# A change to a kernel

A Trainium2 kernel in raw Bass. Each change is traced through the code before it is run; then its result is given, and at the end why.

## The inputs

The reference program's inputs, by name, type and shape:

~~~text
x: float32 [64, 32, 512]
itok_Bx16_0_63: int32 [64, 16]
itok_B_207_1644: int32 [64]
itok_B_0_7: int32 [64]
itok_B_0_23: int32 [64]
itok_B_4_50: int32 [64]
L0_cond_Wq: float32 [4096, 512]
L0_cond_Wk: float32 [1024, 512]
L0_cond_Wv: float32 [1024, 512]
L0_cond_Wo: float32 [512, 4096]
L0_cond_q_norm_w: float32 [128]
L0_cond_k_norm_w: float32 [128]
L0_cond_k_cache: float32 [64, 32, 8, 128]
L0_cond_v_cache: float32 [64, 32, 8, 128]
L1_cond_W: float32 [512, 512]
L1_cond_Wr: float32 [8, 512]
L1_cond_A: float32 [8, 16, 512]
L1_cond_B: float32 [8, 512, 16]
L2_cond_W: float32 [512, 512]
L2_cond_b: float32 [512]
L2_cond_lora_As: float32 [32, 512, 16]
L2_cond_lora_Bs: float32 [32, 16, 512]
L3_cond_A: float32 [64, 512, 16]
L3_cond_B: float32 [64, 16, 512]
~~~

## The kernel

This version passes the check below. Parts that the changes do not touch are left out, as marked.

~~~python
from contextlib import ExitStack
import numpy as np
import concourse.bass as bass
from concourse import mybir
from concourse.alu_op_type import AluOpType as ALU
ACT = mybir.ActivationFunctionType
AX = mybir.AxisListType
F32 = mybir.dt.float32
F32R = mybir.dt.float32r
I32 = mybir.dt.int32
U32 = mybir.dt.uint32
P = 128
B, S, D = 64, 32, 512
DC = D // P
TOK = B * S
TB = P // S
NT = TOK // P
HQ, HK, HD = 32, 8, 128
REP = HQ // HK
NPP, PSIZE, PAGES = 16, 32, 64
L = NPP * PSIZE
KEYS = L + S
KC = L // P
ROWS = REP * S
QUARTER = 4
SLICE = 512
NQ, NK, NV = HQ * HD // SLICE, HK * HD // SLICE, HK * HD // SLICE
NSL = NQ + NK + NV
HS = SLICE // HD
SLOTS = NPP + 2
O_BYTES = 2 * HK * ROWS * 4
# ... lines 32 to 34 left out
HALF = HD // 2
SCALE = float(HD) ** -0.5
# ... lines 37 to 43 left out
ER = E * R1
LOWS = TB * R2
# ... lines 46 to 51 left out
def at_least(engine, sem, value):
    if not (isinstance(value, int) and value <= 0):
        engine.wait_ge(sem, value)
# ... lines 55 to 58 left out
def decoder(nc, x_t, x_rows, w_qkv, wo_t, q_norm_w, k_norm_w, inv_freq, k_pages, v_rows, block_table, seqlens,
            lang, slot2, slot3, w1_t, wr_a_t, b1_rows, w2_t, bias2, a2_rows, b2_rows, b3_rows, a3_rows, out):
    with ExitStack() as whole:
        def sem(name):
            return whole.enter_context(nc.semaphore(name))
        ident = whole.enter_context(nc.sbuf_tensor("ident", [P, P], F32))
        wo_start = nc.sbuf_base
        wo_early = whole.enter_context(nc.sbuf_tensor("wo_early", [P, WO_EARLY, D], F32))
# ... lines 67 to 71 left out
        q_dram = nc.dram_tensor("q_spill", (B, HD, HQ * S), F32, kind="Internal").ap()
        k_dram = nc.dram_tensor("k_spill", (B, HD, HK * S), F32, kind="Internal").ap()
        v_dram = nc.dram_tensor("v_spill", (TOK, HK * HD), F32, kind="Internal").ap()
        o_dram = nc.dram_tensor("o_spill", (B, HD, HQ * S), F32, kind="Internal").ap()
        with nc.Block() as block, ExitStack() as ctx:
            def sb(name, shape, dt=F32):
                return ctx.enter_context(nc.sbuf_tensor(name, shape, dt))
            q_start = nc.sbuf_base
            q_t = sb("q_t", [P, 2, HK, ROWS])
            k_start = nc.sbuf_base
            k_t = sb("k_t", [P, 2, SLOTS, HK, PSIZE])
            v_start = nc.sbuf_base
            v_c = sb("v_c", [P, 2, KC, HK * HD])
            v_row = sb("v_row", [P, 2, KC], I32)
            seq_f = sb("seq_f", [P, B])
            pages = sb("pages", [P, B * NPP], I32)
            page_row = sb("page_row", [P, B * KC], I32)
# ... lines 89 to 106 left out
            def name_values(b, par):
                nc.gpsimd.tensor_add(v_row[:, par], page_row[:, bass.ds(b * KC, KC)],
                                     in_page_i[:, :].broadcast_to([P, KC])).then_inc(v_named, 1)
            def gather_values(pool, par, c):
                pool.indirect_dma_start(
                    out=v_c[:, par, c], out_offset=None, in_=v_rows[:, :],
# ... lines 113 to 115 left out
            def after(name, shape, halves=""):
                at, n = place[0], int(np.prod(shape[1:])) * 4
                place[0] = at + n
                whole_one = nc.alloc_sbuf_tensor_at(name, shape, F32, offset=at)
                return (whole_one, nc.alloc_sbuf_tensor_at(halves, shape, F32R, offset=at)) if halves else whole_one
# ... lines 121 to 135 left out
            assert place[0] <= v_start + KC * HK * HD * 4
# ... lines 137 to 143 left out
            def split_upper(act, t, c):
                act.wait_ge(raw_in[c], 16 * t + 16)
                nc.scalar.activation(o_hi[:, c % 2].rearrange("p h (b s) -> p b h s", s=S),
                                     raw[:, c % 2].rearrange("p (b h s) -> p b h s", b=TB, s=S), ACT.Copy)\
# ... lines 148 to 168 left out
            projected, copied = project(nc, block, sem, ident, *tables, q_t, k_t, v_c, v_named, wo_early, wo_start, stored, loads, x_t, w_qkv, q_norm_w, k_norm_w,
                    inv_freq, block_table, seqlens, q_dram, k_dram, v_dram)
            own_summed = attend(nc, block, sem, projected, copied, ident, *tables, q_t, k_t, v_c, qk_in, v_in, v_named, wo_early, wo_in, lo_early, hi_early,
# ... lines 172 to 175 left out
            finish(nc, block, sem, own_summed, ident, wo_early, wo_in, lo_early, hi_early, early_split, o_stored, buffers, q_start, early_bytes,
                   raw_in, x_rows_in, w_small_in, load_chunk, load_x, load_weights, split_upper, split_lower, lang, slot2, slot3, a2_rows, b2_rows, b3_rows, a3_rows, out)
def project(nc, block, sem, ident, seq_f, pages, page_row, in_page_i, key_index, q_t, k_t, v_c, v_named, wo_early, wo_start, stored, loads,
# ... lines 179 to 181 left out
    KIND = ["q" if i < NQ else "k" if i < NQ + NK else "v" for i in ORDER]
    TILES = NSL * NT
    GROUPS = NT // QUARTER
    QKS = (NQ + NK) * NT
    assert KIND[0] == KIND[-1] == "v" and "v" not in KIND[1:-1]
    with ExitStack() as ctx:
        def sb(name, shape, dt=F32):
            return ctx.enter_context(nc.sbuf_tensor(name, shape, dt))
# ... lines 190 to 198 left out
        v_flat = v_c[:, :, :, :].rearrange("p i c n -> p (i c n)")
# ... lines 200 to 203 left out
        seq_i = part(k_halves[0], X_RAW + HALF, [P, B], I32)
        pos = part(k_halves[0], X_RAW + HALF + B, [P, NT])
        in_page = part(k_halves[0], X_RAW + HALF + B + NT, [P, 1])
        smalls = X_RAW + HALF + B + NT + 1
# ... lines 208 to 210 left out
        part_s = part(k_halves[1], 2 * DC * SLICE, [P, HS, HD])
        norm_q = part(k_halves[0], smalls + 1 + 6 * HS, [P, HD])
        norm_k = part(k_halves[0], smalls + 1 + 6 * HS + HD, [P, HD])
        tabs = [part(v_flat, i * NT * HD, [P, NT, HD]) for i in range(4)]
        straight, crossed = {"q": tabs[0], "k": tabs[1]}, {"q": tabs[2], "k": tabs[3]}
        part_c = part(q_t[:, 0].rearrange("p g n -> p (g n)"), 0, [P, 2, HS, HD])
        roped = part(q_t[:, 1].rearrange("p g n -> p (g n)"), 0, [P, 2, HS, HD])
# ... lines 218 to 223 left out
        squares = sb("squares", [P, 2, HS, HD])
        normed = sb("normed", [P, 2, HS, HD])
# ... lines 226 to 229 left out
        cos, sin = straight["k"][:, :, HALF:HD], crossed["k"][:, :, HALF:HD]
        acc = [ctx.enter_context(nc.psum_tensor(f"acc{i}", [P, SLICE], F32)) for i in range(MM_BANKS)]
        flip = [ctx.enter_context(nc.psum_tensor(f"flip{i}", [P, SLICE], F32)) for i in range(2)]
# ... lines 233 to 237 left out
        def piece(k):
            lo, hi = PIECES[k]
            q = lo // QUARTER
            return slice(lo * P, hi * P), q, slice((lo - q * QUARTER) * P, (hi - q * QUARTER) * P)
# ... lines 242 to 291 left out
        def _(sp):
            half = QUARTER * P // 2
            sp.dma_start(x_raw[:, 0, :, 0:half], x_t[0][:, :, 0:half]).then_inc(x_first, 16)
            for c in range(DC):
                sp.dma_start(w_raw[:, 0, c], w_qkv[ORDER[0]][:, c]).then_inc(w_first[c], 16)
            sp.dma_start(x_raw[:, 0, :, half:2 * half], x_t[0][:, :, half:2 * half]).then_inc(x_in[0], 16)
# ... lines 298 to 321 left out
            def store(s, g):
                buf, i = stage[:, g % 2], ORDER[s]
                last = (s * GROUPS + g + 1) * QUARTER
                if KIND[s] == "v":
                    sp.wait_ge(staged_v, v_before(last))
                    at = (i - NQ - NK) * SLICE
                    dst = v_dram[g * QUARTER * P:(g + 1) * QUARTER * P, at:at + SLICE]
                    sp.dma_start(dst.rearrange("(t p) n -> p t n", p=P),
                                 buf.rearrange("p (t n) -> p t n", n=SLICE)).then_inc(stored[g % 2], 16)
                else:
                    sp.wait_ge(staged_qk, qk_before(last))
                    to, at = (q_dram, i * HS * S) if KIND[s] == "q" else (k_dram, (i - NQ) * HS * S)
                    dst = to[g * QUARTER * TB:(g + 1) * QUARTER * TB, :, at:at + HS * S]
# ... lines 335 to 343 left out
        def _(pool):
# ... lines 345 to 359 left out
            def split(s, c):
                par = s % 2
                if c == 0:
                    w_landed(pool, s)
                    at_least(pool, mm_done, NT * (s - 1))
# ... lines 365 to 368 left out
            def table(to, trig, w, done):
                nc.gpsimd.tensor_mul(to, trig[:, :, :], w.unsqueeze(1).broadcast_to([P, NT, HALF])).then_inc(done, 1)
            def key_table(k):
# ... lines 372 to 375 left out
                to, trig, w = ((straight["k"][:, :, 0:HALF], cos, norm_k[:, 0:HALF]),
                               (cos, cos, norm_k[:, HALF:HD]),
                               (crossed["k"][:, :, 0:HALF], sin, minus_norm[:, 1]),
                               (sin, sin, norm_k[:, 0:HALF]))[k]
                table(to, trig, w, tables_k)
# ... lines 381 to 386 left out
            table(crossed["q"][:, :, HALF:HD], sin, norm_q[:, 0:HALF], crossed_q_done)
# ... lines 388 to 390 left out
            def cross(n):
# ... lines 392 to 395 left out
                at_least(pool, roped_done, m - 1)
                cr = crossed[kind(n)]
                for lo, hi in ((0, HALF), (HALF, 0)):
                    last = nc.gpsimd.tensor_mul(
                        part_c[:, i, :, lo:lo + HALF], normed[:, i, :, hi:hi + HALF],
                        cr[:, t, lo:lo + HALF].unsqueeze(1).broadcast_to([P, HS, HALF]))
                last.then_inc(crossed_done, 1)
# ... lines 403 to 414 left out
            for par in range(2):
                for c in range(KC):
                    gather_values(pool, par, c)
        @block.scalar
        def _(act):
            def upper(k):
# ... lines 421 to 425 left out
                nc.scalar.activation(x_hi[:, :, cols], x_raw[:, q % 2, :, raw], ACT.Copy).then_inc(x_hi_done, 1)
# ... lines 427 to 429 left out
            def wait_stage(n):
                if n % QUARTER == 0:
                    g = group_of(n)
                    at_least(act, stored[g % 2], 16 * (g // 2))
# ... lines 434 to 436 left out
            def stage_turned(n):
                act.wait_ge(flipped, qk_before(n) + 1)
                wait_stage(n)
                nc.scalar.activation(stage_of(n).rearrange("p (b h s) -> p b h s", h=HS, s=S),
                                     flip[n % 2][:, :].rearrange("p (h b s) -> p b h s", h=HS, s=S), ACT.Copy)\
                    .then_inc(staged_qk, 1)
            def stage_values(n):
                act.wait_ge(mm_done, n + 1)
                wait_stage(n)
                nc.scalar.activation(stage_of(n), acc_of(n)[:, :], ACT.Copy).then_inc(staged_v, 1)
            def drain(n):
                m, i = qk_before(n), n % 2
                act.wait_ge(summed, m + 1)
                nc.scalar.activation(rms[:, i], sumsq[:, i], ACT.Sqrt, bias=eps[:, 0:1], scale=1.0 / HD)\
                    .then_inc(rooted, 1)
                act.wait_ge(rstd_done, m + 1)
                at_least(act, roped_done, m - 1)
                for h in range(HS):
                    last = nc.scalar.activation(normed[:, i, h], acc_of(n)[:, h * HD:(h + 1) * HD], ACT.Copy,
                                                scale=rstd[:, i, h:h + 1])
                last.then_inc(drained, 1)
            def square(n):
                act.wait_ge(mm_done, n + 1)
                nc.scalar.activation(squares[:, n % 2], acc_of(n)[:, :].rearrange("p (h d) -> p h d", d=HD),
                                     ACT.Square).then_inc(squared, 1)
            upper(0)
            for c in range(DC):
                act.wait_ge(w_first[c], 16)
                nc.scalar.activation(w_hi[:, 0, c], w_raw[:, 0, c], ACT.Copy).then_inc(w_hi_done, 1)
# ... lines 466 to 481 left out
        def _(dve):
# ... lines 483 to 504 left out
            for i in range(TB):
                q = slice(PSIZE * i, PSIZE * (i + 1))
                last = nc.vector.tensor_scalar(pos[q, :], seq_f[q, i::TB], in_page[q, 0:1], None, ALU.add)
            link(last)
# ... lines 509 to 525 left out
            for i, norm in enumerate((norm_q, norm_k)):
                nc.vector.tensor_scalar(minus_norm[:, i], norm[:, HALF:HD], -1.0, None, ALU.mult).then_inc(minus_done, 1)
            for i in range(TB):
                q = slice(PSIZE * i, PSIZE * (i + 1))
                nc.vector.tensor_scalar(page_row[q, :].rearrange("p (b c) -> p b c", c=KC),
                                        pages[q, :].rearrange("p (b c i) -> p b c i", c=KC, i=TB)[:, :, :, i],
# ... lines 532 to 535 left out
            for half in (slice(0, HALF), slice(HALF, HD)):
                nc.vector.tensor_tensor(straight["q"][:, :, half], cos, norm_q[:, half].unsqueeze(1).broadcast_to([P, NT, HALF]),
                                        ALU.mult).then_inc(straight_q_done, 1)
            dve.wait_ge(straight_q_done, 2)
            def go_straight(n):
# ... lines 541 to 543 left out
                at_least(dve, roped_done, m)
                dve.wait_ge(drained, m + 1)
                nc.vector.tensor_tensor(part_s[:, :, :], normed[:, i],
                                        straight[kind(n)][:, t].unsqueeze(1).broadcast_to([P, HS, HD]),
# ... lines 548 to 552 left out
            def add(n):
# ... lines 554 to 556 left out
                at_least(dve, flipped, m - 1)
# ... lines 558 to 572 left out
        def _(pe):
            pe.wait_ge(ident_done, 2)
            def first_tile():
                toks, bank = slice(0, P), acc_of(0)[:, :]
                pe.wait_ge(x_hi_done, 1)
                for c in range(DC):
                    pe.wait_ge(w_hi_done, c + 1)
                    pe.matmul(bank, x_hi[:, c, toks], w_hi[:, 0, c], start=c == 0, stop=False)
                pe.wait_ge(x_split, 1)
                for c in range(DC):
                    pe.matmul(bank, x_lo[:, c, toks], w_hi[:, 0, c], start=False, stop=False)
                pe.wait_ge(first_split, DC)
                for c in range(DC):
                    last = pe.matmul(bank, x_hi[:, c, toks], w_lo[:, 0, c], start=False, stop=c == DC - 1)
                last.then_inc(mm_done, 1)
            def multiply(n):
                s, t = n // NT, n % NT
                if t == 0:
                    split_wait(pe, s)
                if s == 0 and t in dict(PIECES):
                    pe.wait_ge(x_split, [lo for lo, _ in PIECES].index(t) + 1)
                if is_qk(n - MM_BANKS):
                    pe.wait_ge(drained, qk_before(n - MM_BANKS) + 1)
                elif n >= MM_BANKS:
                    pe.wait_ge(staged_v, v_before(n - MM_BANKS) + 1)
                bank, toks = acc_of(n)[:, :], slice(t * P, (t + 1) * P)
                for c in range(DC):
                    pe.matmul(bank, x_hi[:, c, toks], w_hi[:, s % 2, c], start=c == 0, stop=False)
                    pe.matmul(bank, x_hi[:, c, toks], w_lo[:, s % 2, c], start=False, stop=False)
                    last = pe.matmul(bank, x_lo[:, c, toks], w_hi[:, s % 2, c], start=False, stop=c == DC - 1)
                last.then_inc(mm_done, 1)
            def turn(n):
                m, i = qk_before(n), n % 2
                pe.wait_ge(roped_done, m + 1)
                at_least(pe, staged_qk, m - 1)
                for h in range(HS):
                    last = pe.transpose(flip[i][:, h * P:(h + 1) * P], roped[:, i, h], ident[:, :])
                last.then_inc(flipped, 1)
            first_tile()
            for n in range(1, TILES):
                multiply(n)
                if is_qk(n - 3):
                    turn(n - 3)
        return mm_done, staged_v
def attend(nc, block, sem, projected, copied, ident, seq_f, pages, page_row, in_page_i, key_index, q_t, k_t, v_c, qk_in, v_in, v_named, wo_early,
           wo_in, lo_early, hi_early, hi_early_done, early_split, stored, o_stored, loads, load_chunk, load_first, load_late, split_upper,
           split_lower, wo_t, v_dram, o_dram):
    UNITS = 2 * HK
    PAIRS = B // 2
    BANK = 512
    CUT = 9
    LOW = 2
    QUAD = P // S
    QUADS = HK // QUAD
    SLOTS_P = QUAD
    LAG = 3
    with ExitStack() as ctx:
        def sb(name, shape, dt=F32):
            return ctx.enter_context(nc.sbuf_tensor(name, shape, dt))
        def ps(name, shape):
            return ctx.enter_context(nc.psum_tensor(name, shape, F32))
        v_own = sb("v_own", [P, 2, HK * HD])
        mask = sb("mask", [P, 2, KEYS])
        probs = sb("probs", [P, SLOTS_P, KEYS])
        own = sb("own", [P, 2, QUAD, S])
# ... lines 638 to 644 stand in the diff
        pt_a = [ps(f"pt_a{i}", [P, BANK]) for i in range(2)]
        pt_b = [ps(f"pt_b{i}", [P, BANK]) for i in range(2)]
        o_banks = [ps(f"o_bank{i}", [P, BANK]) for i in range(2)]
        def own_of(n):
            return own[:, n // QUAD % 2].rearrange("p u s -> p (u s)")
        def is_last(n):
            return n % QUAD == QUAD - 1
        assert nc.sbuf_base <= hi_start(nc)
# ... lines 653 to 658 stand in the diff
        masked = sem("masked")
        weighed = sem("weighed")
        inverted = sem("inverted")
        normed = sem("weights_normed")
        turned = sem("weights_turned")
        pt_a_out = sem("pt_a_out")
        pt_b_out = sem("pt_b_out")
        summed = sem("values_summed")
        own_summed = sem("own_values_summed")
        o_out = sem("o_out")
        QK_DMAS = 2 + NPP
        WO_WITH = [range(0, 0), range(0, 2 * HS, HS), range(2 * HS, 4 * HS, HS), range(4 * HS, WO_EARLY, HS)]
        def over_pairs(engine, emit, tail):
            for p in range(PAIRS):
                emit(p, p == 0)
            tail(PAIRS)
# ... lines 675 to 681 stand in the diff
                    sp.dma_start(to, src).then_inc(v_own_in[par], 16)
            def store(b, par):
                sp.wait_ge(o_out, b * QUADS + QUADS)
                sp.dma_start(o_dram[bass.ds(b, 1)].rearrange("b d n -> (b d) n"),
                             o_t[:, par].rearrange("p g n -> p (g n)")).then_inc(o_stored[par], 16)
            def emit(p):
                for par in range(2):
                    b = p * 2 + par
                    early = isinstance(b, int)
                    if not (early and b < 2):
                        sp.wait_ge(scored, (b - 1) * HK)
                        load_keys(sp, b, par)
                        load_queries(sp, b, par)
                    load_v_own(b, par)
                    if early:
                        for h in WO_WITH[b]:
                            sp.dma_start(wo_early[:, h:h + HS], wo_t[:, h:h + HS, :]).then_inc(wo_in, 16)
                    if not (early and b < 2):
                        store(b - 2, par)
            for i in range(2):
                sp.wait_ge(stored[i], 16 * NSL * (NT // QUARTER) // 2)
            sp.wait_ge(own_cleared, 2)
            emit(0)
            emit(1)
            with sp.Fori(2, PAIRS) as p:
                emit(p)
            sp.wait_ge(scored, (B - 1) * HK)
            load_late(sp)
            sp.wait_ge(scored, B * HK)
            for par in range(2):
                sp.wait_ge(o_stored[par], 16 * TB // 2)
            for c in range(2):
                load_chunk(sp, 0, c)
            store(B - 2, 0)
            load_first(sp)
            sp.wait_ge(summed, (B - 1) * HK)
            store(B - 1, 1)
        @block.gpsimd
        def _(pool):
            pool.wait_ge(projected, NSL * NT)
            for par in range(2):
                nc.gpsimd.memset(v_own[:, par], 0.0).then_inc(own_cleared, 1)
            def split_weights(h):
                pool.wait_ge(wo_in, 16 * (WO_EARLY // HS))
                nc.gpsimd.tensor_copy(hi_early[:, h], wo_early[:, h]).then_inc(hi_early_done, 1)
                pool.wait_ge(hi_early_done, h + 1)
                nc.gpsimd.tensor_sub(lo_early[:, h], wo_early[:, h], hi_early[:, h].bitcast(F32)).then_inc(early_split, 1)
            def emit(p):
                for par in range(2):
                    b = p * 2 + par
                    pool.wait_ge(summed, (b - 1) * HK)
                    name_values(b, par)
                    pool.wait_ge(v_named, b + 1)
                    for c in range(KC):
                        at_least(pool, summed, (b - 1) * HK + c)
                        gather_values(pool, par, c)
                    if SPLIT_FROM <= b < SPLIT_FROM + HI_EARLY:
                        split_weights(b - SPLIT_FROM)
            for p in range(1, PAIRS):
                emit(p)
        @block.scalar
        def _(act):
# ... lines 744 to 781 stand in the diff
            def pt_evacuate(n, i):
                dve.wait_ge(turned, n + 1)
                at_least(dve, summed, n - 1)
                nc.vector.tensor_copy(p_t[:, i, 0:LOW].rearrange("p c n -> p (c n)"), pt_a[i][:, 0:LOW * ROWS])\
                    .then_inc(pt_a_out, 1)
            def invert(n, i):
                dve.wait_ge(weighed, n + 1)
                nc.vector.reciprocal(inv_sum[:, i:i + 1], row_sum[:, i:i + 1]).then_inc(inverted, 1)
            def normalise(j):
                inverse = inv_sum[:, j % 2:j % 2 + 1]
                nc.vector.tensor_scalar(own[:, j // QUAD % 2, j % QUAD], probs[:, j % SLOTS_P, L:KEYS], inverse, None, ALU.mult)\
                    .then_inc(normed, 1)
                nc.vector.tensor_scalar(probs[:, j % SLOTS_P, 0:L], probs[:, j % SLOTS_P, 0:L], inverse, None, ALU.mult)\
                    .then_inc(normed, 1)
            def emit(p, first):
                if first:
                    dve.wait_ge(projected, NSL * NT)
                    nc.vector.memset(mask[:, :, L:KEYS], 0.0).then_inc(own_unmasked, 1)
                    dve.wait_ge(own_unmasked, 1)
                for j in range(UNITS):
                    n = p * UNITS + j
                    par, g, i = j // HK, j % HK, j % 2
                    if g == 0:
                        b = p * 2 + par
                        nc.vector.tensor_scalar(mask[:, par, 0:L], key_index[:, :], seq_f[:, bass.ds(b, 1)], NEG,
                                                ALU.is_ge, ALU.mult).then_inc(masked_in, 1)
                        dve.wait_ge(masked_in, b + 1)
                    at_least(dve, turned, n - SLOTS_P + 1)
                    dve.wait_ge(scored, n + 1)
                    nc.vector.tensor_tensor_reduce(out=probs[:, j % SLOTS_P], in0=s_run, in1=mask[:, par], scale=-SCALE,
                                                   scalar=3.0e38, op0=ALU.add, op1=ALU.min,
                                                   accum_out=neg_max[:, i:i + 1]).then_inc(masked, 1)
                    if n >= LAG:
                        pt_evacuate(n - LAG, (n - LAG) % 2)
                    if n >= 1:
                        invert(n - 1, 1 - i)
                        dve.wait_ge(inverted, n)
                        normalise((j - 1) % UNITS)
            def tail(p):
                n = p * UNITS
                pt_evacuate(n - 3, (n - 3) % 2)
                invert(n - 1, 1)
                dve.wait_ge(inverted, n)
                normalise(UNITS - 1)
                for m in (n - 2, n - 1):
                    pt_evacuate(m, m % 2)
                for c in range(2):
                    split_lower(dve, 0, c)
            over_pairs(dve, emit, tail)
        @block.tensor
        def _(pe):
            def score(n, p, j):
                par, g = j // HK, j % HK
                if g == 0:
                    pe.wait_ge(qk_in[par], 16 * QK_DMAS * (p + 1))
                at_least(pe, masked, n)
                if n == 0:
                    pe.wait_ge(copied, NV * NT - 2)
                for columns, slots in ((slice(BANK - CUT * PSIZE, BANK), slice(0, CUT)),
                                       (slice(BANK, BANK - CUT * PSIZE + KEYS), slice(CUT, NPP + 1))):
                    last = pe.matmul(s_bank[:, columns].rearrange("p (s t) -> p s t", t=PSIZE), q_t[:, par, g],
                                     k_t[:, par, slots, g], start=True, stop=True)
                last.then_inc(scored, 1)
            def weigh_values(n):
# ... lines 846 to 869 stand in the diff
                at_least(pe, pt_a_out, n - 1)
                at_least(pe, pt_b_out, n - 1)
                if n == 0:
                    pe.wait_ge(copied, NV * NT)
                pe.wait_ge(normed, 2 * n + 2)
                for c in range(KC):
                    bank, at = (pt_a, c) if c < LOW else (pt_b, c - LOW)
# ... lines 877 to 882 stand in the diff
            def emit(p, first):
                for j in range(UNITS):
                    n = p * UNITS + j
# ... lines 886 to 893 stand in the diff
                n = p * UNITS
                weigh_values(n - 4)
                turn(n - 2)
                weigh_values(n - 3)
# ... lines 898 to 904 stand in the diff
           raw_in, x_rows_in, w_small_in, load_chunk, load_x, load_weights, split_upper, split_lower, lang, slot2, slot3, a2_rows, b2_rows, b3_rows, a3_rows, out):
    GATE_STEPS = 10
    assert R2 == R3
    with ExitStack() as ctx:
        def sb(name, shape, dt=F32):
            return ctx.enter_context(nc.sbuf_tensor(name, shape, dt))
        def ps(name, shape):
            return ctx.enter_context(nc.psum_tensor(name, shape, F32))
        raw, wo_late, lo_late, w1, w1_lo, o_hi, o_lo, o_split, wr_a, b1, b1_lo, bias, x1, up2, up2_lo, down2 = buffers
        assert nc.sbuf_base == early_start
        sb("early_buffers", [P, early_bytes // 4])
        hi_late = sb("hi_late", [P, HQ - HI_EARLY, D], F32R)
        w2_at = nc.sbuf_base
        w2 = sb("w2", [P, DC, D])
        w2_lo = nc.alloc_sbuf_tensor_at("w2_lo", [P, DC, D], F32R, offset=w2_at)
        w1_hi = sb("w1_hi", [P, DC, D], F32R)
        w2_hi = sb("w2_hi", [P, DC, D], F32R)
        ends = [o_start(nc) + i * D * 4 for i in range(4)]
        x = nc.alloc_sbuf_tensor_at("x", [P, D], F32, offset=ends[0])
        x_t = nc.alloc_sbuf_tensor_at("x_t", [P, DC, P], F32, offset=ends[1])
        xt_hi = nc.alloc_sbuf_tensor_at("xt_hi", [P, DC, P], F32R, offset=ends[2])
        xt_lo = nc.alloc_sbuf_tensor_at("xt_lo", [P, DC, P], F32R, offset=ends[3])
        low = sb("low", [P, ER])
        low_halves = sb("low_halves", [P, 2 * ER], F32R)
        low_t = sb("low_t", [P, 2, P], F32R)
        b1_hi = sb("b1_hi", [ER, D], F32R)
        up3_at = nc.sbuf_base
        up3 = sb("up3", [2 * LOWS, D])
        up3_lo = nc.alloc_sbuf_tensor_at("up3_lo", [2 * LOWS, D], F32R, offset=up3_at)
        up2_hi = sb("up2_hi", [2 * LOWS, D], F32R)
        up3_hi = sb("up3_hi", [2 * LOWS, D], F32R)
        ups = ((up2, up2_hi, up2_lo), (up3, up3_hi, up3_lo))
        down3 = sb("down3", [P, TB, DC, R3])
        own2 = sb("own2", [P, TB, R2])
        own3 = sb("own3", [P, TB, R3])
        lang_i = sb("lang_i", [P, NT], I32)
        lang_f = sb("lang_f", [P, NT])
        expert_i = sb("expert_i", [P, E], I32)
        expert = sb("expert", [P, E])
        slots = sb("slots", [1, NT, 2, TB], I32)
        logits = sb("logits", [P, E])
        lang_bias = sb("lang_bias", [P, E])
        highest = sb("highest", [P, 1])
        top = sb("top", [P, E])
        top_i = sb("top_i", [P, E], U32)
        top_f = sb("top_f", [P, E])
        gap = sb("gap", [P, 1])
        ratio = sb("ratio", [P, 1])
        denom = sb("denom", [P, 1])
        gate = sb("gate", [P, 2])
        gates1 = sb("gates1", [P, E])
        gates = sb("gates", [P, E])
        assert nc.sbuf_base <= hi_start(nc)
# ... lines 958 to 993 left out
            return sum(i <= k for i in pieces)
        DVE_PIECES = [k for k in PIECES if k not in POOL_PIECES]
        @block.sync
        def _(sp):
            def follow_chunk(t, c):
                at_least(sp, o_split, t * NCH + c - 1)
                load_chunk(sp, t, c)
            def gather(t, i, wait):
                rows_d, rows_u = (a2_rows, b3_rows)[i], (b2_rows, a3_rows)[i]
                down, up = (down2, down3)[i], ups[i][0]
                _, slot = nc.values_load_multi_w_load_instructions(
                    slots[0:1, bass.ds(t, 1), i].rearrange("o t a -> o (t a)"), engines=[mybir.EngineType.SP],
                    min_val=0, max_val=rows_d.shape[0] - 1, skip_runtime_bounds_check_because="slots name adapters")
                if wait:
                    sp.wait_ge(wide_done, (t - 1) * LAYERS + 2 + i)
                for a in range(TB):
                    sp.dma_start(down[:, a].rearrange("p c r -> p (c r)"),
                                 rows_d[bass.ds(slot[a], 1)].rearrange("s p n -> (s p) n")).then_inc(down_in[i], 16)
                    for first in (0, LOWS):
                        sp.dma_start(up[first + R2 * a:first + R2 * (a + 1), :],
                                     rows_u[bass.ds(slot[a], 1)].rearrange("s r n -> (s r) n")).then_inc(up_in[i], 16)
            def store(t):
                sp.wait_ge(x4_done, t + 1)
                sp.dma_start(out[bass.ds(t * P, P), :], x[:, :]).then_inc(out_stored, 16)
            for i, ids in enumerate((slot2, slot3)):
                sp.dma_start(slots[0:1, :, i], ids.rearrange("(o t a) -> o t a", o=1, a=TB)).then_inc(slots_in, 16)
            sp.dma_start(lang_i[:, :], lang).then_inc(lang_in, 16)
            follow_chunk(0, 2)
            follow_chunk(0, 3)
            load_weights(sp, w2)
            sp.wait_ge(slots_in, 16 * 2)
            gather(0, 0, False)
            gather(0, 1, False)
            for par in range(2):
                sp.wait_ge(o_stored[par], 16 * (B // 2))
            for c in range(NCH - 1):
                follow_chunk(1, c)
            def follow(t, ahead):
                follow_chunk(t + 1, NCH - 1)
                if ahead:
                    follow_chunk(t + 2, 0)
                sp.wait_ge(x2_done, t + 1)
                load_x(sp, t + 1)
                if ahead:
                    follow_chunk(t + 2, 1)
                gather(t + 1, 0, True)
                if ahead:
                    follow_chunk(t + 2, 2)
                store(t)
                gather(t + 1, 1, True)
            with sp.Fori(0, NT - 2) as t:
                follow(t, True)
            follow(NT - 2, False)
            store(NT - 1)
# ... lines 1048 to 1054 stand in the diff
            pool.wait_ge(own_set, 2)
            for own, scale in ((own2, LORA_SCALING), (own3, 1.0)):
                for a in range(TB):
                    nc.gpsimd.memset(own[S * a:S * (a + 1), a, :], scale).then_inc(own_set, 1)
            pool.wait_ge(own_set, 2 + 2 * TB)
            for k in POOL_PIECES:
                pool.wait_ge(wo_hi_done, k - FIRST_PIECE + 1)
                low_half, whole_piece, high_half = wo_lower(k)
                nc.gpsimd.tensor_sub(low_half, whole_piece, high_half).then_inc(wo_split_pool, 1)
            def add_bias(t):
                pool.wait_ge(x_turned, t * LAYERS + 2)
                nc.gpsimd.tensor_add(x[:, :], x[:, :], bias[:, :]).then_inc(x2b_done, 1)
            def lower_up(t, i):
                up, up_hi, up_lo = ups[i]
                pool.wait_ge(up_hi_done[i], t + 1)
                nc.gpsimd.tensor_sub(up_lo[:, :], up[:, :], up_hi[:, :].bitcast(F32)).then_inc(up_split[i], 1)
            pool.wait_ge(w_hi_done, 1)
            nc.gpsimd.tensor_sub(w1_lo[:, :, :], w1[:, :, :], w1_hi[:, :, :].bitcast(F32)).then_inc(w_lo_done, 1)
            pool.wait_ge(w_hi_done, 2)
            nc.gpsimd.tensor_sub(b1_lo[:, :], b1[:, :], b1_hi[:, :].bitcast(F32)).then_inc(w_lo_done, 1)
            pool.wait_ge(w_hi_done, 3)
            nc.gpsimd.tensor_sub(w2_lo[:, :, :], w2[:, :, :], w2_hi[:, :, :].bitcast(F32)).then_inc(w_lo_done, 1)
            pool.wait_ge(w_small_in, 16 * 5)
            with pool.Fori(0, NT) as t:
                lower_up(t, 0)
                lower_up(t, 1)
                add_bias(t)
        @block.scalar
        def _(act):
            def upper(t, c):
                at_least(act, chunk_done, t * NCH + c - 1)
                split_upper(act, t, c)
            def x_turn_out(t, layer):
                act.wait_ge(x_turned, t * LAYERS + layer + 1)
                nc.scalar.activation(x_t[:, :, :].rearrange("p c n -> p (c n)"), turn[:, :], ACT.Copy).then_inc(xt_out, 1)
                if layer < 2:
                    nc.scalar.activation(xt_hi[:, :, :].rearrange("p c n -> p (c n)"), turn[:, :], ACT.Copy).then_inc(xt_hi_done, 1)
            def low_turn_out(t, layer):
                n = 2 * low_width(layer)
                act.wait_ge(low_turned, t * LAYERS + layer + 1)
                nc.scalar.activation(low_t[:, :, :].rearrange("p i n -> p (i n)")[:, 0:n], turn[:, 0:n], ACT.Copy)\
                    .then_inc(low_out, 1)
            def upper_up(t, i):
                up, up_hi, _ = ups[i]
                act.wait_ge(up_in[i], (t + 1) * 16 * 2 * TB)
                nc.scalar.activation(up_hi[:, :], up[:, :], ACT.Copy).then_inc(up_hi_done[i], 1)
            def chain(t, ahead, beyond):
                x_turn_out(t, 0)
                upper_up(t, 0)
                act.wait_ge(gap_done, t + 1)
                nc.scalar.activation(ratio[:, :], gap[:, :], ACT.Exp).then_inc(ratio_done, 1)
                low_turn_out(t, 0)
                upper_up(t, 1)
# ... lines 1108 to 1120 left out
            for k in PIECES:
# ... lines 1122 to 1124 left out
                nc.scalar.activation(hi_late[:, h0:h0 + WO_PIECE], wo_raw(k), ACT.Copy).then_inc(wo_hi_done, 1)
# ... lines 1126 to 1128 left out
            for par in range(2):
                act.wait_ge(o_stored[par], 16 * (B // 2))
            nc.scalar.activation(w1_hi[:, :, :], w1[:, :, :], ACT.Copy).then_inc(w_hi_done, 1)
            nc.scalar.activation(b1_hi[:, :], b1[:, :], ACT.Copy).then_inc(w_hi_done, 1)
            nc.scalar.activation(w2_hi[:, :, :], w2[:, :, :], ACT.Copy).then_inc(w_hi_done, 1)
# ... lines 1134 to 1140 left out
        def _(dve):
# ... lines 1142 to 1157 left out
            def chain(t, par, before, ahead, beyond):
# ... lines 1159 to 1198 left out
                at_least(dve, out_stored, t * 16)
# ... lines 1200 to 1229 left out
            for par in range(2):
                dve.wait_ge(o_stored[par], 16 * (B // 2))
# ... lines 1232 to 1239 left out
        HEAD_START = 4
        @block.tensor
        def _(pe):
            def heads(t, par, h0, h1):
                for h in range(h0, h1):
# ... lines 1245 to 1261 left out
                    last = pe.matmul(projs[par][:, :], o_lo[:, c % 2, i], upper, start=False, stop=h == HQ - 1)
                    if i == CH - 1:
                        last.then_inc(chunk_done, 1)
            def chain(t, par, ahead, beyond):
                at = [HEAD_START]
                def fill(n):
                    for h in range(at[0], at[0] + n):
# ... lines 1269 to 1272 left out
                    at[0] += n
                for layer, (residual, done) in enumerate(((x1, x1_done), (x, x2_done), (x, x3_done))):
                    pe.wait_ge(done, t + 1)
                    for c in range(DC):
                        last = pe.transpose(turn[:, c * P:(c + 1) * P], residual[:, c * P:(c + 1) * P], ident[:, :])
                    last.then_inc(x_turned, 1)
# ... lines 1279 to 1282 left out
                    for c in range(DC):
                        if layer == 0:
                            last = pe.matmul(slim[:, 0:E + ER], x_t[:, c], wr_a[:, c], start=c == 0, stop=c == DC - 1)
                        else:
                            last = pe.matmul(slim[:, 0:LOWS], x_t[:, c], (down2, down3)[layer - 1][:, :, c, :],
                                             start=c == 0, stop=c == DC - 1)
                    last.then_inc(slim_done, 1)
                    if layer < 2:
                        w_hi, w_lo = ((w1_hi, w1_lo), (w2_hi, w2_lo))[layer]
                        if layer == 0:
                            at_least(pe, x4_done, t)
# ... lines 1294 to 1305 left out
                    for i in range(2 * low_width(layer) // P):
                        last = pe.transpose(turn[:, i * P:(i + 1) * P], low_halves[:, i * P:(i + 1) * P].bitcast(F32), ident[:, :])
                    last.then_inc(low_turned, 1)
                    fill((3, 3, 4)[layer])
                    pe.wait_ge(low_out, t * LAYERS + layer + 1)
                    if layer == 0:
# ... lines 1312 to 1315 left out
                        last = pe.matmul(wide[:, :], low_t[:, 1], b1_hi[:, :], start=False, stop=True)
                    else:
# ... lines 1318 to 1320 left out
                        last = pe.matmul(wide[:, :], low_t[:, 0], up_lo[:, :], start=False, stop=True)
                    last.then_inc(wide_done, 1)
                    fill((2, 2, 0)[layer])
                assert at[0] == HQ + HEAD_START
# ... lines 1325 to 1334 left out
def kernel(**inputs):
# ... lines 1336 to 1343 left out
    exponent = np.arange(0, HD, 2, dtype=np.float32) / np.float32(HD)
    arrays = {
# ... lines 1346 to 1348 left out
        "wo_t": a["L0_cond_Wo"].T.reshape(HQ, HD, D).transpose(1, 0, 2),
# ... lines 1350 to 1352 left out
        "k_pages": a["L0_cond_k_cache"].transpose(0, 3, 2, 1).reshape(PAGES, HD, HK * PSIZE),
        "v_rows": a["L0_cond_v_cache"].reshape(PAGES * PSIZE, HK * HD),
        "block_table": a["itok_Bx16_0_63"].reshape(B * NPP),
# ... lines 1356 to 1376 left out
    return r.results[0]["out_x"].reshape(B, S, D)
~~~

## The check

Each version is built for the chip and then run in the instruction-level simulator with its race detector on. The run must end, and the outputs must be finite and agree with the reference within bounds. A version can fail by a data race, a semaphore race, a deadlock, NaN or inf, wrong values, a read of memory that it has not written, or a refusal by the build. The simulator fills memory that was never written with NaN and refuses most reads of bytes that still belong to an earlier tile.

## Change 1, to the kernel above

~~~diff
--- before.py
+++ after.py
@@ -638,7 +638,8 @@
         neg_max = sb("neg_max", [P, 2])
         row_sum = sb("row_sum", [P, 2])
         inv_sum = sb("inv_sum", [P, 2])
-        p_t = sb("p_t", [P, 2, KC + 1, ROWS])
+        p_t = sb("p_t", [P, 2, KC, ROWS])
+        own_t = sb("own_t", [P, QUADS, ROWS])
         o_t = nc.alloc_sbuf_tensor_at("o_t", [P, 2, HK, ROWS], F32, offset=o_start(nc))
         s_bank = ps("s_bank", [P, 2 * BANK])
         s_run = s_bank[:, BANK - CUT * PSIZE:BANK - CUT * PSIZE + KEYS]
@@ -653,6 +654,7 @@
         load_keys, load_queries, name_values, gather_values = loads
         v_own_in = [sem("v_own_in0"), sem("v_own_in1")]
         own_cleared = sem("own_cleared")
+        own_out = sem("own_weights_out")
         own_unmasked = sem("own_unmasked")
         scored = sem("scored")
         masked_in = sem("mask_built")
@@ -675,7 +677,7 @@
         @block.sync
         def _(sp):
             def load_v_own(b, par):
-                at_least(sp, own_summed, (b - 1) * QUADS)
+                at_least(sp, own_summed, b - 1)
                 for a in range(QUAD):
                     to = v_own[a * S:(a + 1) * S, par].rearrange("p (q a d) -> p q a d", a=QUAD, d=HD)[:, :, a]
                     src = v_dram[bass.ds(b * S, S), :].rearrange("s (q a d) -> s q a d", a=QUAD, d=HD)[:, :, a]
@@ -744,38 +746,41 @@
             def pt_evacuate(n, i):
                 act.wait_ge(turned, n + 1)
                 at_least(act, summed, n - 1)
-                upto = KC + 1 if is_last(n) else KC
+                nc.scalar.activation(p_t[:, i, LOW:KC].rearrange("p c n -> p (c n)"), pt_b[i][:, 0:(KC - LOW) * ROWS],
+                                     ACT.Copy).then_inc(pt_b_out, 1)
                 if is_last(n):
-                    at_least(act, own_summed, n // QUAD)
-                nc.scalar.activation(p_t[:, i, LOW:upto].rearrange("p c n -> p (c n)"), pt_b[i][:, 0:(upto - LOW) * ROWS],
-                                     ACT.Copy).then_inc(pt_b_out, 1)
-            def o_evacuate(quad):
-                b, q = quad // QUADS, quad % QUADS
-                act.wait_ge(own_summed, quad + 1)
-                if q == 0:
+                    at_least(act, own_summed, n // HK)
+                    nc.scalar.activation(own_t[:, n // QUAD % QUADS], pt_b[i][:, (KC - LOW) * ROWS:(KC - LOW + 1) * ROWS],
+                                         ACT.Copy).then_inc(own_out, 1)
+            def o_evacuate(b, bank):
+                act.wait_ge(own_summed, b + 1)
+                if bank == 0:
                     at_least(act, o_stored[b % 2], b // 2 * 16)
-                nc.scalar.activation(o_t[:, b % 2, q * QUAD:(q + 1) * QUAD].rearrange("p g n -> p (g n)"),
-                                     o_banks[quad % 2][:, :], ACT.Copy).then_inc(o_out, 1)
+                to = o_t[:, b % 2].rearrange("p (q k a) n -> p q k (a n)", q=QUADS, k=2)[:, :, bank]
+                nc.scalar.activation(to, o_banks[bank][:, :].rearrange("p (q m) -> p q m", q=QUADS), ACT.Copy)\
+                    .then_inc(o_out, 1)
             def emit(p, first):
                 for j in range(UNITS):
                     n = p * UNITS + j
+                    whole = n >= HK + QUAD and n % HK == QUAD
+                    if whole:
+                        o_evacuate(n // HK - 1, 0)
                     if n >= LAG:
                         pt_evacuate(n - LAG, (n - LAG) % 2)
-                    if n >= 2 * QUAD and n % QUAD == 0:
-                        o_evacuate(n // QUAD - 2)
+                    if whole:
+                        o_evacuate(n // HK - 1, 1)
                     act.wait_ge(masked, n + 1)
                     nc.scalar.activation(probs[:, j % SLOTS_P], probs[:, j % SLOTS_P], ACT.Exp, scale=-1.0,
                                          bias=neg_max[:, j % 2:j % 2 + 1],
                                          accum_out=row_sum[:, j % 2:j % 2 + 1]).then_inc(weighed, 1)
             def tail(p):
                 n = p * UNITS
-                pt_evacuate(n - 3, (n - 3) % 2)
-                o_evacuate(n // QUAD - 2)
-                for m in (n - 2, n - 1):
+                for m in (n - 3, n - 2, n - 1):
                     pt_evacuate(m, m % 2)
                 for c in range(2):
                     split_upper(act, 0, c)
-                o_evacuate(n // QUAD - 1)
+                for bank in range(2):
+                    o_evacuate(n // HK - 1, bank)
             over_pairs(act, emit, tail)
         @block.vector
         def _(dve):
@@ -846,24 +851,31 @@
                 par, g, i = n // HK % 2, n % HK, n % 2
                 if g == 0:
                     pe.wait_ge(v_in[par], 16 * KC * (n // UNITS + 1))
-                if n % QUAD == 0:
-                    at_least(pe, o_out, n // QUAD - 1)
+                if opens_bank(n):
+                    at_least(pe, o_out, 2 * (n // HK) - 1 + bank_of(n))
                 pe.wait_ge(pt_a_out, n + 1)
                 for c in range(KC):
                     if c == LOW:
                         pe.wait_ge(pt_b_out, n + 1)
-                    last = pe.matmul(o_of(n), v_c[:, par, c, g * HD:(g + 1) * HD], p_t[:, i, c], start=n % QUAD == 0 and c == 0, stop=False)
+                    last = pe.matmul(o_of(n), v_c[:, par, c, g * HD:(g + 1) * HD], p_t[:, i, c],
+                                     start=opens_bank(n) and c == 0, stop=False)
                 last.then_inc(summed, 1)
+            def bank_of(n):
+                return n % QUAD // 2
+            def opens_bank(n):
+                return n % HK in (0, 2)
             def o_of(n):
-                at = n % QUAD * ROWS
-                return o_banks[n // QUAD % 2][:, at:at + ROWS]
-            def weigh_own(quad):
-                par = quad // QUADS % 2
-                if quad % QUADS == 0:
-                    pe.wait_ge(v_own_in[par], 16 * QUAD * (quad // (2 * QUADS) + 1))
-                for n in range(quad * QUAD, quad * QUAD + QUAD):
-                    g = n % HK
-                    last = pe.matmul(o_of(n), v_own[:, par, g * HD:(g + 1) * HD], p_t[:, 1, KC], start=False, stop=is_last(n))
+                at = (n % HK // QUAD * 2 + n % 2) * ROWS
+                return o_banks[bank_of(n)][:, at:at + ROWS]
+            def weigh_own(b):
+                pe.wait_ge(v_own_in[b % 2], 16 * QUAD * (b // 2 + 1))
+                pe.wait_ge(own_out, (b + 1) * QUADS)
+                for q in range(QUADS):
+                    for a in (0, 2, 1, 3):
+                        n = b * HK + q * QUAD + a
+                        g, half = n % HK, slice(bank_of(n) * P // 2, (bank_of(n) + 1) * P // 2)
+                        last = pe.matmul(o_of(n), v_own[half, b % 2, g * HD:(g + 1) * HD], own_t[half, q], start=False,
+                                         stop=q == QUADS - 1 and a % 2 == 1)
                 last.then_inc(own_summed, 1)
             def turn(n):
                 i = n % 2
@@ -877,6 +889,7 @@
                     last = pe.transpose(bank[i][:, at * ROWS:(at + 1) * ROWS],
                                         probs[:, n % SLOTS_P, c * P:(c + 1) * P], ident[:, :])
                 if is_last(n):
+                    at_least(pe, own_out, n // QUAD - 1)
                     at = KC - LOW
                     last = pe.transpose(pt_b[i][:, at * ROWS:(at + 1) * ROWS], own_of(n), ident[:, :])
                 last.then_inc(turned, 1)
@@ -886,8 +899,8 @@
                     score(n, p, j)
                     if n >= LAG + 1:
                         weigh_values(n - LAG - 1)
-                        if is_last(n - LAG - 1):
-                            weigh_own((n - LAG - 1) // QUAD)
+                        if (n - LAG - 1) % HK == HK - 1:
+                            weigh_own((n - LAG - 1) // HK)
                     if n >= 2:
                         turn(n - 2)
             def tail(p):
@@ -898,7 +911,7 @@
                 turn(n - 1)
                 weigh_values(n - 2)
                 weigh_values(n - 1)
-                weigh_own(n // QUAD - 1)
+                weigh_own(n // HK - 1)
             over_pairs(pe, emit, tail)
         return own_summed
 def finish(nc, block, sem, own_summed, ident, wo_early, wo_in, lo_early, hi_early, early_split, o_stored, buffers, early_start, early_bytes,
@@ -1048,7 +1061,7 @@
             sp.wait_ge(out_stored, 16 * NT)
         @block.gpsimd
         def _(pool):
-            pool.wait_ge(own_summed, 2 * B)
+            pool.wait_ge(own_summed, B)
             nc.gpsimd.iota(expert_i[:, :], [[1, E]], base=0, channel_multiplier=0).then_inc(expert_set, 1)
             for own in (own2, own3):
                 nc.gpsimd.memset(own[:, :, :], 0.0).then_inc(own_set, 1)
~~~

### Trace

1. The hunks in order.
- `p_t` loses its `KC + 1` slot, and a new SBUF tile `own_t [P, QUADS, ROWS]` takes the transposed own weights.
- New semaphore `own_out`.
- `load_v_own` waits `own_summed >= b - 1`; the semaphore now counts batches.
- ScalarE: `pt_evacuate` is split into a copy that increments `pt_b_out` and, on last units, a second copy into `own_t` that increments `own_out`. `o_evacuate` goes by batch and bank.
- PE: `o_of`, `opens_bank` and `bank_of` relayout `o_banks`. `weigh_own(b)` uses 64-partition halves.
- `turn` gains `at_least(pe, own_out, n // QUAD - 1)`.
- The `weigh_own` calls and the Pool wait become per batch.

2. Constants: QUAD=4, QUADS=2, HK=8, KC=4, LOW=2, UNITS=16, PAIRS=32, LAG=3. Space: `p_t` gives back 2*128*4 = 1024 bytes per partition and `own_t` takes 2*128*4 = 1024, so the sum does not move.

3. Is the new bank layout consistent? Units 0,1,4,5 of a batch go to bank 0 at columns 0, 128, 256, 384; units 2,3,6,7 go likewise to bank 1. `opens_bank` starts at n%8 = 0 and 2, the first write in each bank. The Trainium skill's PSUM page says a start clears the whole bank's bits and later groups on disjoint columns overwrite first, so one start per bank is right. The own matmuls then accumulate. `o_evacuate` reads (q, a, n) and writes head q*4 + bank*2 + a, which matches `o_of`. Closed by `at = (n % HK // QUAD * 2 + n % 2) * ROWS`.

4. Do the half-row matmuls drop terms? Own keys of unit a sit on partitions 32a to 32a+31 of `own_t`; `load_v_own` fills `v_own[a * S:(a + 1) * S]` for heads with g%4 = a, and the rest was zeroed by memset. Units 0,1 need partitions 0 to 63, units 2,3 need 64 to 127; `half` gives exactly that. Starts 0 and 64 are legal row positions. Different row tiles of one tiling mode must not write one bank and quadrant together; `half` follows `bank_of(n)`, which pairs row 0 with bank 0 and row 64 with bank 1 every time. No fault.

5. Do the `o_banks` waits hold or cycle? `weigh_own(b)` is issued at PE trip 8b+11 and needs `own_out >= 2b+2`, produced at ScalarE trip 8b+10 by `pt_evacuate(8b+7)`. That needs `turned >= 8b+8` (PE trip 8b+9), `summed >= 8b+6` (same trip, earlier) and `own_summed >= b` (PE trip 8b+3). ScalarE trip 8b+12 evacuates both banks. PE trip 8b+12 runs `weigh_values(8b+8)`, which waits `o_out >= 2b+1`; trip 8b+14 waits 2b+2. For b=0 the first evacuation is at n=12. For b=62 it is at n=508, and the tail does b=63. No cycle.

6. Do the SP waits still fit? `load_v_own(b)` needs batch b-2 finished: `own_summed >= b-1`, met at PE trip 8b-5, before any score of batch b. `store(b)` waits `o_out >= 2b+2`, and two increments per batch still hold. `o_evacuate(b, 0)` waits the store of b-2. Pool waits `own_summed >= 64`, the exact total. Other uses of `own_summed` in left-out lines cannot be seen.

7. `own_t` ordering: slot 0 is rewritten for n=8b+3 at ScalarE trip 8b+6 after `own_summed >= b`; PE reads after `own_out >= 2b+2`. Both directions are closed.

8. Is the `pt_b` own region safe? It is always `pt_b[1]`, columns 256 to 383, since last units are odd. `turn(8b+7)` rewrites it after unit 8b+3, which needs `own_out >= 2b+1`; the new wait asks `n // QUAD - 1` = 2b. That is one short. However, `at_least(pe, pt_b_out, n - 1)` asks 8b+6, so the copies of units 8b+4 and 8b+5 are done, and these follow the own copy of 8b+3 on ScalarE, which the skill describes as strict FIFO. `drain` likewise signals only its `last`. `turn(8b+11)` is also covered by `weigh_own(b)`. Those columns are ordered.

9. What about the turn between? `turn(8b+5)` writes `pt_b[1]` columns 0 to 255. It is not a last unit, so it has no `own_out` wait. Its `pt_b_out` wait is n-1 = 8b+4, met by the first copy of `pt_evacuate(8b+3)`. The second copy, reading `pt_b[i][:, (KC - LOW) * ROWS:...]` from the same bank, is issued only after that increment. Formerly one activation read both and carried the increment.

10. Does anything else order the two? PE trip 8b+7 is `score(8b+7)`, `weigh_values(8b+3)`, `turn(8b+5)`. The score waits `masked >= 8b+7`, from VectorE. `weigh_values` waits `pt_b_out >= 8b+4`, the same early increment. `turn` waits `normed` for 8b+5, which comes from `weighed >= 8b+6`, the exponential of 8b+5, issued at ScalarE trip 8b+5, before `pt_evacuate(8b+3)` at trip 8b+6. `weigh_own` is not in this trip, since 8b+3 is not the batch's last. No wait covers the own copy. With b=0: the ScalarE read of `pt_b[1]` for unit 3 against the PE transposes of unit 5.

11. After unit 8b+7 the matching `turn(8b+9)` follows `weigh_own(b)`, whose `own_out` wait closes it. Only the middle quad of each batch is open. Bytes are disjoint, but the skill's PSUM page says two engines on one bank and quadrant collide even at disjoint columns, and asks for guarding by bank. In time, two fp32 matmuls of `weigh_values(8b+3)` and the `pt_a` transposes stand between the increment and the write, so an actual overlap is possible rather than certain.

12. Weighing: values, counts, space and progress close. The open point is the unordered pair on `pt_b[1]`, once per batch, from splitting the evacuation with `pt_b_out` on the first half only. If ordering is judged by bank, it is met at unit 5 of batch 0; if judged by bytes alone, nothing else printed fails. The forecast is a PSUM bank conflict, with real doubt because the columns are disjoint.

Verdict before the run: it fails with a data race (chance of passing: 46 in 100).

### Result

The version failed with a data race.

~~~text
PsumBankConflict: PSUM bank conflict (core 0): PE WRITE(pt_b1) and the earlier Activation READ(pt_b1) both use PSUM bank 5, partitions 0-31, and nothing orders them: the earlier instruction is Activation instruction #1178 and engine PE is only synchronized with Activation instructions through #1177.
Prior Instruction I-10568 : ACT Activation out=[dt.float32@own_t_set:[[256, 128], [1, 128]]] in=[dt.float32@pt_b1_set+256:[[512, 128], [1, 128]], 0, 1, 0] func=ActivationFunctionType.Copy  update:S[own_weights_out]++1
Current Instruction I-19533 :  PE Matmult out=[dt.float32@pt_b1_set:[[512, 128], [1, 128]]] in=[dt.float32@ident_set:[[128, 128], [1, 128]], dt.float32@probs_set+800:[[2176, 128], [1, 128]]] start_tensor_calc=True stop_tensor_calc=True is_transpose=True tile_size=(128, 128) tile_position=(0, 0) 
~~~

## Trying a fix

Steps 9 and 10 found this: Activation #1178, updating own_weights_out, reads pt_b1 columns 256 to 383, while the PE transpose in bank 5 is synchronized only through #1177, the pt_b_out copy. Every turn must wait for own copies of last units through n - 2: (n - 1) // QUAD.

~~~diff
--- before.py
+++ after.py
@@ -882,4 +882,5 @@
                 at_least(pe, pt_a_out, n - 1)
                 at_least(pe, pt_b_out, n - 1)
+                at_least(pe, own_out, (n - 1) // QUAD)
                 if n == 0:
                     pe.wait_ge(copied, NV * NT)
@@ -890,5 +891,4 @@
                                         probs[:, n % SLOTS_P, c * P:(c + 1) * P], ident[:, :])
                 if is_last(n):
-                    at_least(pe, own_out, n // QUAD - 1)
                     at = KC - LOW
                     last = pe.transpose(pt_b[i][:, at * ROWS:(at + 1) * ROWS], own_of(n), ident[:, :])
~~~

turn(5) now asks own_out >= 1, so bank 5 is free before its first transpose. In general turn(8b+5) runs at PE trip 8b+7 and its copy at ScalarE trip 8b+6, behind own_summed >= b from PE trip 8b+3, so no cycle forms. No space changes. The remaining risk is the tail, where both o_banks of batch 63 are evacuated after split_upper, and left-out lines of finish that reuse banks or count own_summed. Chance of passing: 85 in 100.

The patched version passed the check.

The pass confirms that the new wait orders the pair; the patched version was not run on a chip. The patch cures the fault and gives up only the overlap of that own copy with the next `turn` on its bank. "Every turn must wait" is false: only n = 8b+5 lacked cover, and the other waits add no order. The removed `own_out` line was redundant. The forecast's doubt about `finish` was a guess at left-out lines.

## Why change 1 failed

The deciding rule is that PSUM is guarded by bank and quadrant, not by address; it comes from the Trainium skill's PSUM page. In the starting kernel one activation read both parts of `pt_b[i]`, and its increment of `pt_b_out` covered them. By that page a TensorE write overlapping a ScalarE read in one bank and quadrant raises `PSUM_COLLISION` and mostly spoils the read, so on a chip the own copy could take wrong data when the two overlap (not run).

The trace in hindsight. Steps 9 and 10 decided it, and both hold. Step 11 is false in "Only the middle quad of each batch is open": QUADS is 2, so it is the first quad, ending at unit 8b+3. The result settles the doubt in step 12 whether ordering is judged by bank: it is. Step 8 leans on ScalarE's strict FIFO, which the skill states. Step 6 left open other uses of `own_summed` in left-out lines; the patched version shows no fault there in the simulator.

To carry over. When one PSUM evacuation is split in two with separate semaphores, check that each later access of another engine to that bank and quadrant is ordered after the last read, by its own wait or an earlier one, even if the columns are disjoint.
